# A change to a kernel

A Trainium2 kernel in raw Bass. Each change is traced through the code before it is run; then its result is given, and at the end why.

## The reference

~~~python
import numpy as np
import jax
import jax.numpy as jnp
def _softmax(x, axis=-1):
    return jax.nn.softmax(x, axis=axis)
def _gelu(x):
    return jax.nn.gelu(x, approximate=True)
def _silu(x):
    return jax.nn.silu(x)
def _sigmoid(x):
    return jax.nn.sigmoid(x)
def _layernorm(x, axis=-1, eps=1e-05):
    m = jnp.mean(x, axis=axis, keepdims=True)
    v = jnp.var(x, axis=axis, keepdims=True)
    return (x - m) / jnp.sqrt(v + eps)
def _scatter_add(tgt, idx, src, axis=0):
    return tgt.at[idx].add(src)
def _segment_sum(src, seg, n):
    return jax.ops.segment_sum(src, seg, n)
kernel_name = 'mk_gnn_preln_d2_gnn_r32_71ac7e'
def setup_inputs(seed: int=0):
    np.random.seed(seed)
    _w = jnp.asarray
    def _rec_inputs():
        import jax
        import jax.numpy as jnp
        _gk = jax.random.key(seed)
        x = -0.000202 + 1 * jax.random.normal(jax.random.fold_in(_gk, 1), (3125, 128), jnp.float32)
        _s = jax.random.randint(jax.random.fold_in(_gk, 2), (25000,), 0, 3125, jnp.int32)
        _d = jax.random.randint(jax.random.fold_in(_gk, 3), (25000,), 0, 3125, jnp.int32)
        _loop = jnp.arange(3125, dtype=jnp.int32)
        src = jnp.concatenate([_s, _d, _loop])
        dst = jnp.concatenate([_d, _s, _loop])
        _o = jnp.argsort(dst, stable=True)
        src = src[_o]
        dst = dst[_o]
        edge_attr_128 = 5.93493e-05 + 1.00006 * jax.random.normal(jax.random.fold_in(_gk, 11), (53125, 128), jnp.float32)
        return (x, src, dst, edge_attr_128)
    x, src, dst, edge_attr_128 = _rec_inputs()
    def _L0_gnn_setup():
        import jax, jax.numpy as jnp
        import numpy as np
        N_NODES = 50000
        def sage_conv(x, src, dst, Wl, bl, Wr, n_nodes):
            msg = x[src]
            summed = jax.ops.segment_sum(msg, dst, num_segments=n_nodes)
            ones = jnp.ones((src.shape[0], 1), dtype=x.dtype)
            cnt = jax.ops.segment_sum(ones, dst, num_segments=n_nodes)
            agg = summed / jnp.maximum(cnt, 1.0)
            return agg @ Wl.T + bl + x @ Wr.T
        key = jax.random.key(seed)
        ks = jax.random.split(key, 12)
        d = 128
        E = 25000
        x = jax.random.normal(ks[0], (N_NODES, d), dtype=jnp.float32)
        edge_index = jax.random.randint(ks[1], (2, E), 0, N_NODES, dtype=jnp.int64)
        s = 0.05
        mk = lambda k: jax.random.normal(k, (d, d), dtype=jnp.float32) * s
        return {'x': x, 'edge_index': edge_index, 'W1l': mk(ks[2]), 'b1': jnp.zeros((d,), jnp.float32), 'W1r': mk(ks[3]), 'W2l': mk(ks[4]), 'b2': jnp.zeros((d,), jnp.float32), 'W2r': mk(ks[5]), 'W3l': mk(ks[6]), 'b3': jnp.zeros((d,), jnp.float32), 'W3r': mk(ks[7])}
    _L0_gnn_all = _L0_gnn_setup()
    _L0_gnn_in = {k: v for k, v in _L0_gnn_all.items() if k in ('W1l', 'b1', 'W1r', 'W2l', 'b2', 'W2r', 'W3l', 'b3', 'W3r')}
    del _L0_gnn_all
    def _L1_gnn_setup():
        import jax, jax.numpy as jnp
        import numpy as np
        N = 50000
        E = 18750
        D = 128
        def _mlp(x, W1, b1, W2, b2):
            h = jax.nn.gelu(x @ W1 + b1, approximate=False)
            return h @ W2 + b2
        key = jax.random.key(seed)
        ks = jax.random.split(key, 12)
        s = 1.0 / np.sqrt(D)
        inp = {'x': jax.random.normal(ks[0], (N, D), dtype=jnp.float32), 'edge_index': jax.random.randint(ks[1], (2, E), 0, N, dtype=jnp.int64), 'edge_attr': jax.random.normal(ks[2], (E, D), dtype=jnp.float32), 'We1': jax.random.uniform(ks[3], (D, D), jnp.float32, -s, s), 'be1': jax.random.uniform(ks[4], (D,), jnp.float32, -s, s), 'We2': jax.random.uniform(ks[5], (D, D), jnp.float32, -s, s), 'be2': jax.random.uniform(ks[6], (D,), jnp.float32, -s, s), 'Wu1': jax.random.uniform(ks[7], (D, D), jnp.float32, -s, s), 'bu1': jax.random.uniform(ks[8], (D,), jnp.float32, -s, s), 'Wu2': jax.random.uniform(ks[9], (D, D), jnp.float32, -s, s), 'bu2': jax.random.uniform(ks[10], (D,), jnp.float32, -s, s), 'eps': jnp.zeros((1,), dtype=jnp.float32)}
        return inp
    _L1_gnn_all = _L1_gnn_setup()
    _L1_gnn_in = {k: v for k, v in _L1_gnn_all.items() if k in ('We1', 'be1', 'We2', 'be2', 'Wu1', 'bu1', 'Wu2', 'bu2', 'eps')}
    del _L1_gnn_all
    return {'x': x, 'src': src, 'dst': dst, 'edge_attr_128': edge_attr_128, 'L0_gnn_W1l': _L0_gnn_in['W1l'], 'L0_gnn_b1': _L0_gnn_in['b1'], 'L0_gnn_W1r': _L0_gnn_in['W1r'], 'L0_gnn_W2l': _L0_gnn_in['W2l'], 'L0_gnn_b2': _L0_gnn_in['b2'], 'L0_gnn_W2r': _L0_gnn_in['W2r'], 'L0_gnn_W3l': _L0_gnn_in['W3l'], 'L0_gnn_b3': _L0_gnn_in['b3'], 'L0_gnn_W3r': _L0_gnn_in['W3r'], 'L1_gnn_We1': _L1_gnn_in['We1'], 'L1_gnn_be1': _L1_gnn_in['be1'], 'L1_gnn_We2': _L1_gnn_in['We2'], 'L1_gnn_be2': _L1_gnn_in['be2'], 'L1_gnn_Wu1': _L1_gnn_in['Wu1'], 'L1_gnn_bu1': _L1_gnn_in['bu1'], 'L1_gnn_Wu2': _L1_gnn_in['Wu2'], 'L1_gnn_bu2': _L1_gnn_in['bu2'], 'L1_gnn_eps': _L1_gnn_in['eps']}
def reference(x, src, dst, edge_attr_128, L0_gnn_W1l, L0_gnn_b1, L0_gnn_W1r, L0_gnn_W2l, L0_gnn_b2, L0_gnn_W2r, L0_gnn_W3l, L0_gnn_b3, L0_gnn_W3r, L1_gnn_We1, L1_gnn_be1, L1_gnn_We2, L1_gnn_be2, L1_gnn_Wu1, L1_gnn_bu1, L1_gnn_Wu2, L1_gnn_bu2, L1_gnn_eps):
    import jax
    import jax.numpy as jnp
    def _L0_gnn_ref(x, edge_index, W1l, b1, W1r, W2l, b2, W2r, W3l, b3, W3r):
        import jax, jax.numpy as jnp
        import numpy as np
        N_NODES = 50000
        def sage_conv(x, src, dst, Wl, bl, Wr, n_nodes):
            msg = x[src]
            summed = jax.ops.segment_sum(msg, dst, num_segments=n_nodes)
            ones = jnp.ones((src.shape[0], 1), dtype=x.dtype)
            cnt = jax.ops.segment_sum(ones, dst, num_segments=n_nodes)
            agg = summed / jnp.maximum(cnt, 1.0)
            return agg @ Wl.T + bl + x @ Wr.T
        src, dst = (edge_index[0], edge_index[1])
        n = x.shape[0]
        h = jax.nn.relu(sage_conv(x, src, dst, W1l, b1, W1r, n))
        h = jax.nn.relu(sage_conv(h, src, dst, W2l, b2, W2r, n))
        return sage_conv(h, src, dst, W3l, b3, W3r, n)
    def _L1_gnn_ref(x, edge_index, edge_attr, We1, be1, We2, be2, Wu1, bu1, Wu2, bu2, eps):
        import jax, jax.numpy as jnp
        import numpy as np
        N = 50000
        E = 18750
        D = 128
        def _mlp(x, W1, b1, W2, b2):
            h = jax.nn.gelu(x @ W1 + b1, approximate=False)
            return h @ W2 + b2
        src, dst = (edge_index[0], edge_index[1])
        messages = _mlp(x[src] + edge_attr, We1, be1, We2, be2)
        aggregated = jax.ops.segment_sum(messages, dst, num_segments=x.shape[0])
        return _mlp((1.0 + eps) * x + aggregated, Wu1, bu1, Wu2, bu2)
    edge_index = jnp.stack([src, dst])
    h = jnp.maximum(_layernorm(x, axis=-1), 0.0)
    x = x + _L0_gnn_ref(h, edge_index, L0_gnn_W1l, L0_gnn_b1, L0_gnn_W1r, L0_gnn_W2l, L0_gnn_b2, L0_gnn_W2r, L0_gnn_W3l, L0_gnn_b3, L0_gnn_W3r)
    h = jnp.maximum(_layernorm(x, axis=-1), 0.0)
    x = x + _L1_gnn_ref(h, edge_index, edge_attr_128, L1_gnn_We1, L1_gnn_be1, L1_gnn_We2, L1_gnn_be2, L1_gnn_Wu1, L1_gnn_bu1, L1_gnn_Wu2, L1_gnn_bu2, L1_gnn_eps)
    return x
_drawn_inputs = setup_inputs
def setup_inputs(seed=0):
    import zlib
    import numpy as np
    out = dict(_drawn_inputs(seed))
    spreads = {'L0_gnn_b1': (0.0, 0.371), 'L0_gnn_b2': (0.0, 0.1), 'L0_gnn_b3': (0.0, 0.1)}
    factors = {'L1_gnn_bu1': 2.963}
    for name, (base, spread) in spreads.items():
        noise = np.random.default_rng([zlib.crc32(name.encode()), seed]).standard_normal(out[name].shape)
        drawn = base * np.exp(spread * noise) if base else spread * noise
        out[name] = jnp.asarray(drawn.astype(out[name].dtype))
    for name, factor in factors.items():
        out[name] = (out[name] * factor).astype(out[name].dtype)
    return out
~~~

## The kernel

This version passes the check below. Parts that the changes do not touch are left out, as marked.

~~~python
from contextlib import ExitStack
import numpy as np
import concourse.bass as bass
from concourse import mybir
ALU = mybir.AluOpType
ACT = mybir.ActivationFunctionType
AX = mybir.AxisListType
F32 = mybir.dt.float32
BF16 = mybir.dt.bfloat16
I32 = mybir.dt.int32
F16 = mybir.dt.float16
P = 128
D = 128
BANK = 512
EPS_LN = 1e-5
class Shapes:
    def __init__(self, n_nodes, n_edges):
        self.N, self.E = n_nodes, n_edges
        self.NP = 125
        self.NB = n_nodes // self.NP
        self.EP = 125
        self.TG = 5
        self.NG = n_edges // (self.EP * self.TG)
# ... lines 24 to 30 stand in the diff
        assert self.NT % self.DT == 1 and self.DG % 4 == 0
RING = 10
SB_RING = 5
PS_RING = 2
def semaphores(nc, ctx, prefix=""):
    taken = []
    def sem(name):
        taken.append(nc.alloc_semaphore(prefix + name))
        return taken[-1]
    def clear():
        nc.clear_and_free_semaphores(taken)
        nc.all_engine_barrier()
    ctx.callback(clear)
    return sem
def chunk(s, c):
    return min(BANK, s.N - c * BANK)
def gnn_kernel(nc, t, out):
    s = Shapes(t["x"].shape[0], t["src"].shape[0])
    table = nc.dram_tensor("table", (s.N, D), F32, kind="Internal").ap()
    counts = nc.dram_tensor("counts", (s.NB, s.N), F16, kind="Internal").ap()
    lists = {n: nc.dram_tensor("list_" + n, (P, s.NT + RING), dt, kind="Internal").ap()
             for n, dt in (("src_idx", I32), ("dst_abs", F32), ("dst_rel", F32))}
    engines = (nc.sync, nc.gpsimd, nc.scalar, nc.vector, nc.tensor)
    with ExitStack() as ctx:
# ... lines 55 to 59 left out
        k["ps"] = ctx.enter_context(nc.psum_tensor("ps", [P, 8 * BANK], F32))
        tensors(ctx, ident=([P, P], F32), hn=([P, s.NB * D], F32), spill=([1, 1], I32), starts=([1, s.NG], I32),
                eps1=([P, 1], F32), ones=([P, P], F32),
                **{n: ([P, D], F32) for n in ("W1l", "W1r", "W2l", "W2r", "W3l", "W3r")},
                **{n: ([1, D], F32) for n in ("b1", "b2", "b3")})
        with ExitStack() as first:
            tensors(first, x=([P, s.NB * D], F32), iota=([P, BANK], F32), iota16=([P, BANK], F16),
                    zeros=([P, BANK], BF16), src_idx=([P, s.NT + RING], I32), dst_abs=([P, s.NT], F32),
                    dst_rel=([P, s.NT], F32))
# ... lines 69 to 93 left out
        tensors(ctx, src_idx=([P, s.NT + RING], I32), dst_abs=([P, s.NT], F32), dst_rel=([P, s.NT], F32),
                iota=([P, BANK], F32), zeros=([P, BANK], BF16), cnt1=([1, s.N], F32), hT=([P, s.N], F32),
                aT=([P, s.N + s.W], F32), rcntT=([P, s.N], F32), x=([P, s.NB * D], F32),
# ... lines 97 to 100 left out
        def edges(kind, name):
            for first in range(0, s.CH, 4):
# ... lines 103 to 105 left out
                take_sums(nc, s, k, first, n)
        with nc.If(spill):
# ... lines 108 to 111 left out
            turn_rows(nc, s, k, table, None, "turn0")
            for layer in (1, 2, 3):
                edges("sage", f"sage{layer}")
                sage_nodes(nc, s, k, table, layer)
        with nc.Else():
            for e in engines:
                e.nop()
            count_row(nc, s, k, counts)
        residual(nc, s, k)
        layer_norm(nc, s, k, "ln1")
        turn_rows(nc, s, k, table, "We1", "turn3")
        with nc.If(spill):
            for e in engines:
                e.nop()
            edges("gine", "gine")
# ... lines 127 to 133 stand in the diff
        def sb(name, shape, dt=F32):
            return ctx.enter_context(nc.sbuf_tensor(name, shape, dt))
        sem = semaphores(nc, ctx)
        raw = {n: sb(n + "_raw", [P, D]) for n in ("W1l", "W1r", "W2l", "W2r", "W3l", "W3r")}
        ed = {n: sb(n + "_raw", [P, s.EP * s.TG], I32) for n in ("src", "dst")}
        srcf = sb("srcf", [P, s.EP * s.TG])
        dstf = sb("dstf", [P, s.EP * s.TG])
        relf = sb("relf", [P, s.EP * s.TG])
        col = sb("col", [P, 4])
        epst = sb("epst", [1, 1])
        viol = sb("viol", [1, 1])
        iota_i = sb("iota_i", [P, BANK], I32)
        loaded, small, turned, made, chain = sem("loaded"), sem("small"), sem("turned"), sem("made"), sem("chain")
        edges_in, x_in, ev = sem("edges_in"), sem("x_in"), sem("ev")
        G, T = s.NG, s.TG
        block = ctx.enter_context(nc.Block())
        @block.sync
        def _(sp):
            for n in ("src", "dst"):
                sp.dma_start(ed[n][0:G, :], t[n].rearrange("(g e) -> g e", g=G)).then_inc(edges_in, 16)
# ... lines 154 to 163 left out
        def _(pool):
            nc.gpsimd.iota(iota_i[:, :], pattern=[[1, BANK]], base=0, channel_multiplier=0).then_inc(made, 1)
            nc.gpsimd.memset(k["ident"][:, :], 0.0).then_inc(chain, 1)
            pool.wait_ge(chain, 1)
            nc.gpsimd.affine_select(out=k["ident"][:, :], in_=k["ident"][:, :], compare_op=ALU.not_equal,
                                    fill=1.0, base=0, pattern=[[-1, P]], channel_multiplier=1).then_inc(made, 1)
            nc.gpsimd.memset(k["ones"][:, :], 1.0).then_inc(made, 1)
            nc.gpsimd.memset(k["zeros"][:, :], 0.0).then_inc(made, 1)
        @block.vector
        def _(dve):
            n = [0]
            def step(ins):
                n[0] += 1
                ins.then_inc(ev, 1)
                dve.wait_ge(ev, n[0])
# ... lines 179 to 181 left out
            step(dve.tensor_copy(dstf[0:G, :], ed["dst"][0:G, :]))
# ... lines 183 to 191 left out
            step(dve.tensor_reduce(viol[0:1, :], k["ps"][0:1, 3 * BANK + G:3 * BANK + 2 * G], AX.X, ALU.max))
            step(dve.tensor_copy(k["spill"][0:1, :], viol[0:1, :]))
            dve.wait_ge(made, 1)
            step(dve.tensor_copy(k["iota"][:, :], iota_i[:, :]))
# ... lines 196 to 198 left out
                step(dve.tensor_copy(k[w][:, :], k["ps"][:, 4 * BANK + i * D:4 * BANK + (i + 1) * D]))
            step(dve.tensor_scalar(k["eps1"][:, :], k["ps"][:, 6 * BANK:6 * BANK + 1], 1.0, None, ALU.add))
        @block.tensor
        def _(pe):
# ... lines 203 to 209 left out
            pe.transpose(k["ps"][0:1, 3 * BANK + G:3 * BANK + 2 * G], col[0:G, 3:4],
                         k["ident"][0:G, 0:G]).then_inc(turned, 1)
# ... lines 212 to 217 left out
def layer_norm(nc, s, k, name):
    with ExitStack() as ctx:
        st = ctx.enter_context(nc.sbuf_tensor(name + "_st", [P, 4, s.NB], F32))
        sq = ctx.enter_context(nc.sbuf_tensor(name + "_sq", [P, s.NB, D], F32))
        sem = semaphores(nc, ctx, name)
        dn, rt = sem("_dn"), sem("_rt")
        block = ctx.enter_context(nc.Block())
# ... lines 225 to 230 left out
        def _(dve):
            n = [0]
            def step(ins):
                n[0] += 1
                ins.then_inc(dn, 1)
                dve.wait_ge(dn, n[0])
# ... lines 237 to 247 left out
        def _(act):
            act.wait_ge(dn, 6)
            act.activation(st[0:s.NP, 0, :], st[0:s.NP, 3, :], ACT.Sqrt).then_inc(rt, 1)
def turn_rows(nc, s, k, table, weight, name):
    with ExitStack() as ctx:
        sem = semaphores(nc, ctx, name)
        turned, kept, mixed, out_ready, stored = sem("t"), sem("k"), sem("m"), sem("o"), sem("s")
        g = ctx.enter_context(nc.sbuf_tensor(name + "_g", [P, s.NB, D], F32))
        block = ctx.enter_context(nc.Block())
# ... lines 257 to 259 left out
        def _(pe):
            for c in range(nch):
                for b in range(c * per, min(s.NB, (c + 1) * per)):
                    ins = pe.transpose(k["ps"][:, (c % 7) * BANK + (b % per) * D:(c % 7) * BANK + (b % per) * D + s.NP],
                                       k["hn"][0:s.NP, b * D:(b + 1) * D], k["ident"][0:s.NP, 0:s.NP])
                ins.then_inc(turned, 1)
            if weight:
                for b in range(s.NB):
# ... lines 268 to 273 left out
                    ins = pe.matmul(o, k["ones"][0:1, 0:s.NP], k["be1"][0:1, :], start=False, stop=True)
                    if b % per == per - 1 or b == s.NB - 1:
                        ins.then_inc(mixed, 1)
# ... lines 277 to 292 left out
        def _(sp):
            src = k["hn"][0:s.NP, :].rearrange("p (b d) -> p b d", d=D)
            if weight:
                src = g[0:s.NP, :, :]
                sp.wait_ge(out_ready, nch)
            sp.dma_start(table.rearrange("(b p) d -> p b d", p=s.NP), src).then_inc(stored, 16)
            sp.wait_ge(stored, 16)
def zero_sums(nc, s, k, n):
    with ExitStack() as ctx:
        block = ctx.enter_context(nc.Block())
        @block.tensor
        def _(pe):
            for c in range(n):
                pe.matmul(k["ps"][:, c * BANK:(c + 1) * BANK], k["zeros"][:, 0:P], k["zeros"][:, :],
                          start=True, stop=False, skip_group_check=True)
def take_sums(nc, s, k, first, n):
    with ExitStack() as ctx:
        block = ctx.enter_context(nc.Block())
        @block.vector
        def _(dve):
            for c in range(first, first + n):
                dve.tensor_copy(k["aT"][:, c * BANK:c * BANK + chunk(s, c)],
                                k["ps"][:, (c - first) * BANK:(c - first) * BANK + chunk(s, c)])
def tile_loop(eng, s, step):
    n = s.NT // RING
    with eng.Fori(0, n) as i:
        for j in range(RING):
            step(i, j)
    for j in range(s.NT - n * RING):
        step(n, j)
def ahead(s, i, j, d):
    if isinstance(i, int) and i * RING + j + d >= s.NT:
# ... lines 325 to 369 stand in the diff
                    ).then_inc(gathered[j], 16)
                tile_loop(pool, s, step)
        if gine:
            @block.sync
# ... lines 374 to 399 stand in the diff
                dve.tensor_copy(slot_idx[0:s.EP, 0:LEAD], k["src_idx"][0:s.EP, 0:LEAD]).then_inc(slot_ready, LEAD)
# ... lines 401 to 489 stand in the diff
                elif sage:
                    pe.wait_ge(gathered[j], (i + 1) * 16)
# ... lines 492 to 514 stand in the diff
        block = ctx.enter_context(nc.Block())
        @block.vector
        def _(dve):
            dve.tensor_copy(k["cnt1"][0:1, :], k["aT"][0:1, 0:s.N]).then_inc(done, 1)
            dve.wait_ge(done, 1)
            dve.tensor_scalar(k["aT"][:, 0:s.N], k["aT"][:, 0:s.N], 1.0, None, ALU.max).then_inc(done, 1)
            dve.wait_ge(done, 2)
            dve.reciprocal(k["rcntT"][:, :], k["aT"][:, 0:s.N]).then_inc(done, 1)
            dve.wait_ge(done, 3)
def sage_nodes(nc, s, k, table, layer):
    last = layer == 3
    with ExitStack() as ctx:
        sem = semaphores(nc, ctx, f"nodes{layer}_")
        mean_ready, mixed, new_ready, turned, rows_ready, stored = (
            sem("mean_ready"), sem("mixed"), sem("new_ready"), sem("turned"), sem("rows_ready"), sem("stored"))
        block = ctx.enter_context(nc.Block())
        per = BANK // D
        nq = -(-s.NB // per)
        def cols(name, c):
            return k[name][:, c * BANK:c * BANK + chunk(s, c)]
        @block.vector
        def _(dve):
            for c in range(s.CH):
                dve.tensor_tensor(cols("aT", c), cols("aT", c), cols("rcntT", c), ALU.mult).then_inc(mean_ready, 1)
            for q in range(nq):
                nb = min(per, s.NB - q * per)
                dve.wait_ge(turned, q + 1)
                src = k["ps"][0:s.NP, q * BANK:q * BANK + nb * D]
                dve.tensor_copy(k["hn"][0:s.NP, q * BANK:q * BANK + nb * D], src).then_inc(rows_ready, 1)
        @block.tensor
        def _(pe):
            for c in range(s.CH):
                pe.wait_ge(mean_ready, c + 1)
                pe.matmul(cols("ps", c), k[f"W{layer}l"][:, :], cols("aT", c), start=True, stop=False)
                pe.matmul(cols("ps", c), k[f"W{layer}r"][:, :], cols("hT", c), start=False, stop=True).then_inc(mixed, 1)
            pe.wait_ge(new_ready, s.CH)
            for q in range(nq):
                for b in range(q * per, min(s.NB, (q + 1) * per)):
                    ins = pe.transpose(k["ps"][0:s.NP, b * D:(b + 1) * D], k["hT"][:, b * s.NP:(b + 1) * s.NP], k["ident"][:, :])
                ins.then_inc(turned, 1)
        @block.scalar
        def _(act):
            for c in range(s.CH):
                act.wait_ge(mixed, c + 1)
                act.activation(cols("hT", c), cols("ps", c), ACT.Identity if last else ACT.Relu,
                               bias=k[f"b{layer}c"][:, 0:1]).then_inc(new_ready, 1)
        if not last:
            @block.sync
            def _(sp):
                sp.wait_ge(rows_ready, nq)
                sp.dma_start(table.rearrange("(b p) d -> p b d", p=s.NP), k["hn"][0:s.NP, :].rearrange("p (b d) -> p b d", d=D)).then_inc(stored, 16)
                sp.wait_ge(stored, 16)
def gine_nodes(nc, s, k, out):
    with ExitStack() as ctx:
        sem = semaphores(nc, ctx, "gine_nodes_")
        msg_mixed, u_ready, v_mixed, v_ready, y_mixed, y_ready, stored = (
            sem("msg_mixed"), sem("u_ready"), sem("v_mixed"), sem("v_ready"), sem("y_mixed"),
            sem("y_ready"), sem("stored"))
        block = ctx.enter_context(nc.Block())
# ... lines 574 to 578 left out
        def _(dve):
            for c in range(s.CH):
                dve.wait_ge(msg_mixed, c + 1)
                dve.scalar_tensor_tensor(out=cols("rcntT", c), in0=cols("hT", c), scalar=k["eps1"][:, 0:1],
                                         in1=cols("ps", c), op0=ALU.mult, op1=ALU.add).then_inc(u_ready, 1)
            for q in range(nq):
                w = min(per, s.NB - q * per) * D
                dve.wait_ge(y_mixed, q + 1)
                dve.tensor_tensor(k["x"][0:s.NP, q * BANK:q * BANK + w], k["x"][0:s.NP, q * BANK:q * BANK + w],
                                  k["ps"][0:s.NP, q * BANK:q * BANK + w], ALU.add).then_inc(y_ready, 1)
        @block.tensor
        def _(pe):
# ... lines 591 to 598 left out
            for q in range(nq):
                for b in range(q * per, min(s.NB, (q + 1) * per)):
                    o = k["ps"][0:s.NP, b * D:(b + 1) * D]
                    pe.matmul(o, k["hT"][:, b * s.NP:(b + 1) * s.NP], k["Wu2"][:, :], start=True, stop=False)
                    ins = pe.matmul(o, k["ones"][0:1, 0:s.NP], k["bu2"][0:1, :], start=False, stop=True)
                ins.then_inc(y_mixed, 1)
        @block.scalar
        def _(act):
            for c in range(s.CH):
                act.wait_ge(v_mixed, c + 1)
                act.activation(cols("hT", c), cols("ps", c), ACT.Gelu, bias=k["bu1"][:, 0:1]).then_inc(v_ready, 1)
        @block.sync
        def _(sp):
            sp.wait_ge(y_ready, nq)
            sp.dma_start(out.rearrange("(b p) d -> p b d", p=s.NP),
                         k["x"][0:s.NP, :].rearrange("p (b d) -> p b d", d=D)).then_inc(stored, 16)
            sp.wait_ge(stored, 16)
def save_lists(nc, s, k, lists):
    with ExitStack() as ctx:
        stored = semaphores(nc, ctx)("lists_stored")
        block = ctx.enter_context(nc.Block())
        @block.sync
        def _(sp):
            sp.dma_start(lists["src_idx"][:, :], k["src_idx"][:, :]).then_inc(stored, 16)
            for n in ("dst_abs", "dst_rel"):
                sp.dma_start(lists[n][0:s.EP, 0:s.NT], k[n][0:s.EP, :]).then_inc(stored, 16)
            sp.wait_ge(stored, 48)
def load_second(nc, s, t, k, lists):
    with ExitStack() as ctx:
        sem = semaphores(nc, ctx)
        loaded, made = sem("second_loaded"), sem("second_made")
        iota_i = ctx.enter_context(nc.sbuf_tensor("iota_i2", [P, BANK], I32))
        block = ctx.enter_context(nc.Block())
# ... lines 632 to 647 left out
        def _(pool):
            nc.gpsimd.iota(iota_i[:, :], pattern=[[1, BANK]], base=0, channel_multiplier=0).then_inc(made, 1)
            nc.gpsimd.memset(k["zeros"][:, :], 0.0)
            pool.wait_ge(made, 1)
            nc.gpsimd.tensor_copy(k["iota"][:, :], iota_i[:, :])
def residual(nc, s, k):
    with ExitStack() as ctx:
        block = ctx.enter_context(nc.Block())
        @block.vector
        def _(dve):
            dve.tensor_tensor(k["x"][0:s.NP, :], k["x"][0:s.NP, :], k["hn"][0:s.NP, :], ALU.add)
def dense_keys(nc, s, t, k):
    main, half, tail = s.DG // 2, s.EP * s.DT, s.EP
    with ExitStack() as ctx:
        def sb(name, shape, dt=F32):
            return ctx.enter_context(nc.sbuf_tensor("dk_" + name, shape, dt))
        sem = semaphores(nc, ctx, "dk_")
# ... lines 665 to 675 left out
        block = ctx.enter_context(nc.Block())
        ps = k["ps"]
        n_main = [0]
        @block.sync
        def _(sp):
            for n in ("src", "dst"):
                sp.dma_start(raw[n, "m"][:, :], t[n][0:main * 2 * half].rearrange("(g e) -> g e", g=main)
                             ).then_inc(loaded, 16)
                sp.dma_start(raw[n, "t"][:, :], t[n][main * 2 * half:s.E].rearrange("(a e) -> a e", a=1)
                             ).then_inc(loaded, 16)
        @block.vector
        def _(dve):
            def step(ins):
                n_main[0] += 1
                ins.then_inc(ev, 1)
                dve.wait_ge(ev, n_main[0])
            dve.wait_ge(loaded, 64)
            for part, groups in (("m", 2), ("t", 1)):
                src, dst, qi, q, r, fix, key = (w[n, part][:, :] for n in ("src", "dst", "qi", "q", "r", "fix", "key"))
                step(dve.tensor_copy(src, raw["src", part][:, :]))
                step(dve.tensor_copy(dst, raw["dst", part][:, :]))
# ... lines 697 to 726 left out
            G = s.DG
# ... lines 728 to 753 left out
        def _(pe):
# ... lines 755 to 762 left out
            for q in range(4):
                ins = pe.transpose(ps[0:1, 3 * BANK + q * main:3 * BANK + (q + 1) * main], ends["m"][:, q:q + 1],
# ... lines 765 to 769 left out
def build_adjacency(nc, s, k):
    U = 4
    CREDIT = U - 1
    EVEN = s.NP + s.NP % 2
    cols = s.NB * s.DW
    G = s.DG
    with ExitStack() as ctx:
        sem = semaphores(nc, ctx, "adj_")
        keys = ctx.enter_context(nc.sbuf_tensor("key_onehot", [P, U, s.DT, cols], F16))
        lows = ctx.enter_context(nc.sbuf_tensor("low_onehot", [P, U, s.DT, P], F16))
        nexts = ctx.enter_context(nc.sbuf_tensor("next_onehot", [P, U, s.DT, s.NB], F16))
        iota_i = ctx.enter_context(nc.sbuf_tensor("iota_i3", [P, BANK], I32))
        iota = ctx.enter_context(nc.sbuf_tensor("iota_16", [P, BANK], F16))
        made, onehots, summed, kept = sem("made"), sem("onehots"), sem("summed"), sem("kept")
        block = ctx.enter_context(nc.Block())
# ... lines 785 to 796 left out
        def _(pool):
            pool.iota(iota_i[:, :], pattern=[[1, BANK]], base=0, channel_multiplier=0).then_inc(made, 1)
            pool.wait_ge(made, 1)
            pool.tensor_copy(iota[:, :], iota_i[:, :]).then_inc(made, 1)
            pool.memset(lows[:, :, :, EVEN:P - 1], 0.0)
            pool.memset(lows[:, :, :, P - 1:P], 1.0).then_inc(made, 1)
# ... lines 803 to 824 left out
        def _(pe):
            pe.sem_inc(summed, CREDIT)
            def group(i, gg):
# ... lines 828 to 835 left out
                if not alone:
                    for j in range(s.DT):
                        ins = pe.matmul(k["ps"][:, bank(gg):bank(gg) + s.NB], lows[0:s.EP, (gg - 1) % U, j, :],
# ... lines 839 to 852 left out
def dense_counts(nc, s, k, counts):
    with ExitStack() as ctx:
        sem = semaphores(nc, ctx, "dc_")
        c16 = ctx.enter_context(nc.sbuf_tensor("c16", [s.NB, s.N], F16))
        one16 = ctx.enter_context(nc.sbuf_tensor("one16", [s.NB, 1], F16))
        stored, loaded, made, done = sem("stored"), sem("loaded"), sem("made"), sem("done")
        block = ctx.enter_context(nc.Block())
        @block.sync
        def _(sp):
            sp.dma_start(counts.rearrange("(a b) n -> a b n", a=1), k["adj"][P - 1:P, :, 0:s.N]).then_inc(stored, 16)
            sp.wait_ge(stored, 16)
            sp.dma_start(c16[:, :], counts).then_inc(loaded, 16)
        @block.vector
        def _(dve):
            dve.memset(one16[:, :], 1.0).then_inc(made, 1)
            dve.wait_ge(done, 1)
            dve.tensor_scalar(k["rcnt"][0:s.NP, :], k["ps"][0:s.NP, 0:s.NB], 1.0, None, ALU.max).then_inc(made, 1)
            dve.wait_ge(made, 2)
            dve.reciprocal(k["rcnt"][0:s.NP, :], k["rcnt"][0:s.NP, :])
        @block.tensor
        def _(pe):
            pe.wait_ge(made, 1)
            pe.wait_ge(loaded, 16)
            for b in range(s.NB):
                ins = pe.matmul(k["ps"][0:s.NP, b:b + 1], c16[:, b * s.NP:(b + 1) * s.NP], one16[:, :],
                                start=True, stop=True)
            ins.then_inc(done, 1)
def count_row(nc, s, k, counts):
    with ExitStack() as ctx:
        sem = semaphores(nc, ctx, "cr_")
        c16 = ctx.enter_context(nc.sbuf_tensor("c16r", [s.NB, s.N], F16))
        one16 = ctx.enter_context(nc.sbuf_tensor("one16r", [s.NB, 1], F16))
        loaded, made, done = sem("loaded"), sem("made"), sem("done")
        block = ctx.enter_context(nc.Block())
        @block.sync
        def _(sp):
            sp.dma_start(c16[:, :], counts).then_inc(loaded, 16)
        @block.vector
        def _(dve):
            dve.memset(one16[:, :], 1.0).then_inc(made, 1)
            for c in range(s.CH):
                dve.wait_ge(done, c + 1)
                dve.tensor_copy(k["cnt1"][0:1, c * BANK:c * BANK + chunk(s, c)],
                                k["ps"][0:1, c * BANK:c * BANK + chunk(s, c)])
        @block.tensor
        def _(pe):
            pe.wait_ge(made, 1)
            pe.wait_ge(loaded, 16)
            for c in range(s.CH):
                pe.matmul(k["ps"][0:1, c * BANK:c * BANK + chunk(s, c)], one16[:, :],
                          c16[:, c * BANK:c * BANK + chunk(s, c)], start=True, stop=True).then_inc(done, 1)
def dense_layers(nc, s, k):
# ... lines 905 to 907 left out
    with ExitStack() as ctx:
        def sb(name, shape, dt=F32):
            return ctx.enter_context(nc.sbuf_tensor(name, shape, dt))
        sem = semaphores(nc, ctx, "dl_")
        parts = sb("parts", [P, 3, s.NB, D], BF16)
        root = sb("root", [P, s.NB * D])
        turn = sb("turn", [P, per * s.NP])
# ... lines 915 to 919 left out
        block = ctx.enter_context(nc.Block())
        ps = k["ps"]
        D_BANK, O_BANK, T_BANK, R_BANK = (0, 1), 2, 3, 4
        def blocks(q):
            return min(per, s.NB - q * per)
        def rows(a, q):
# ... lines 926 to 931 left out
        def _(pe):
            def stage_o(l, q):
# ... lines 934 to 937 left out
                for j in range(blocks(q)):
                    ins = pe.matmul(ps[0:s.NP, O_BANK * BANK + j * D:O_BANK * BANK + (j + 1) * D],
                                    turn[:, j * s.NP:(j + 1) * s.NP], k[f"W{l}l"][:, :], start=True, stop=True)
                ins.then_inc(o_ready, 1)
            def stage_t(l, q):
# ... lines 943 to 947 left out
                for j in range(blocks(q)):
                    b = q * per + j
                    ins = pe.transpose(ps[:, T_BANK * BANK + j * s.NP:T_BANK * BANK + (j + 1) * s.NP],
                                       k["hn"][0:s.NP, b * D:(b + 1) * D], k["ident"][0:s.NP, 0:s.NP])
                ins.then_inc(t_ready, 1)
            def stage_r(l, q):
# ... lines 954 to 957 left out
                for j in range(blocks(q)):
                    o = ps[0:s.NP, R_BANK * BANK + j * D:R_BANK * BANK + (j + 1) * D]
                    pe.matmul(o, turn[:, j * s.NP:(j + 1) * s.NP], k[f"W{l + 1}r"][:, :], start=True, stop=False)
                    ins = pe.matmul(o, k["ones"][0:1, 0:s.NP], k[f"b{l + 1}"][0:1, :], start=False, stop=True)
# ... lines 962 to 973 left out
            for l in range(1, L + 1):
                for q in range(NQ):
# ... lines 976 to 979 left out
                    for b in range(s.NB):
# ... lines 981 to 984 left out
                        for i in range(3):
                            ins = pe.matmul(ps[:, D_BANK[n % 2] * BANK:D_BANK[n % 2] * BANK + width],
                                            parts[0:s.NP, i, b, :], k["adj"][0:s.NP, b, q * per * s.NP:q * per * s.NP + width],
                                            start=b == 0 and i == 0, stop=b == s.NB - 1 and i == 2)
                    ins.then_inc(summed, 1)
            stage_o(L, NQ - 1)
        @block.scalar
        def _(act):
# ... lines 993 to 1001 left out
            def split_high(l, q):
# ... lines 1003 to 1005 left out
                act.copy(part(0, q), rows(k["hn"], q)).then_inc(high, 1)
# ... lines 1007 to 1026 left out
        def _(dve):
# ... lines 1028 to 1032 left out
            def split_rest(l, q):
# ... lines 1034 to 1037 left out
                dve.tensor_tensor(rest_rows(q), rows(k["hn"], q), part(0, q), ALU.subtract).then_inc(rest1, 1)
# ... lines 1039 to 1042 left out
            for l in range(1, L + 1):
                for q in range(NQ):
# ... lines 1045 to 1051 left out
                    for j in range(blocks(q)):
                        b = q * per + j
                        ins = dve.scalar_tensor_tensor(
# ... lines 1055 to 1058 left out
                    if l == L:
                        ins.then_inc(h_ready, 1)
                        continue
                    ins.then_inc(scaled, 1)
                    count[0] += 1
                    dve.wait_ge(scaled, count[0])
                    dve.tensor_scalar(rows(k["hn"], q), rows(k["hn"], q), 0.0, None, ALU.max).then_inc(h_ready, 1)
# ... lines 1066 to 1072 left out
        def _(pool):
            for l in range(L):
                for q in range(NQ):
                    n = l * NQ + q
                    pool.wait_ge(rest1, n + 1)
                    pool.tensor_copy(part(1, q), rest_rows(q)).then_inc(mid, 1)
                    pool.wait_ge(mid, n + 1)
                    pool.tensor_tensor(part(2, q), rest_rows(q), part(1, q), ALU.subtract).then_inc(low, 1)
INPUTS = ("x", "src", "dst", "edge_attr_128", "L0_gnn_W1l", "L0_gnn_b1", "L0_gnn_W1r", "L0_gnn_W2l", "L0_gnn_b2",
          "L0_gnn_W2r", "L0_gnn_W3l", "L0_gnn_b3", "L0_gnn_W3r", "L1_gnn_We1", "L1_gnn_be1", "L1_gnn_We2",
          "L1_gnn_be2", "L1_gnn_Wu1", "L1_gnn_bu1", "L1_gnn_Wu2", "L1_gnn_bu2", "L1_gnn_eps")
def kernel(**inputs):
    import concourse.bacc as bacc
    from concourse.bass_utils import run_bass_kernel_spmd
    nc = bacc.Bacc("TRN2", target_bir_lowering=False, num_devices=1)
# ... lines 1088 to 1093 stand in the diff
    gnn_kernel(nc, t, out)
    r = run_bass_kernel_spmd(nc, [arrays], core_ids=[0])
    return r.results[0]["out"]
~~~

## The check

Each version is built for the chip and then run in the instruction-level simulator with its race detector on. The run must end, and the outputs must be finite and agree with the reference within bounds. A version can fail by a data race, a semaphore race, a deadlock, NaN or inf, wrong values, a read of memory that it has not written, or a refusal by the build. The simulator fills memory that was never written with NaN and refuses most reads of bytes that still belong to an earlier tile.

## Change 1, to the kernel above

~~~diff
--- before.py
+++ after.py
@@ -24,7 +24,7 @@
         self.NT = self.NG * self.TG
         assert self.NP * self.NB == n_nodes and self.NT * self.EP == n_edges and self.NG % 2 == 1
         self.CH = -(-n_nodes // BANK)
-        self.W = 128
+        self.W = 48
         self.DT = 2
         self.DG = self.NT // self.DT
         self.DW = BANK // self.NB
@@ -127,7 +127,7 @@
         with nc.Else():
             for e in engines:
                 e.nop()
-            edge_pass(nc, s, t, k, table, "gine", None, "ginew")
+            window_pass(nc, s, t, k, table)
         gine_nodes(nc, s, k, out)
 def prepare(nc, s, t, k):
     with ExitStack() as ctx:
@@ -325,45 +325,38 @@
         return None
     return (i, j + d) if j + d < RING else (i + 1, j + d - RING)
 def edge_pass(nc, s, t, k, table, kind, chunks, name):
-    windowed = chunks is None
-    first, n_ch = chunks or (0, 0)
-    W = s.W if windowed else sum(chunk(s, first + c) for c in range(n_ch))
+    first, n_ch = chunks
+    W = sum(chunk(s, first + c) for c in range(n_ch))
     gine, sage = kind == "gine", kind == "sage"
     R, Z = SB_RING, PS_RING
-    OR = R if windowed else 1
-    LEAD = RING - OR
+    LEAD = RING - 1
     TC = s.TG + 1
-    dst = k["dst_rel"] if windowed else k["dst_abs"]
+    dst = k["dst_abs"]
     with ExitStack() as ctx:
         def sb(n, shape, dt=F32):
             return ctx.enter_context(nc.sbuf_tensor(name + n, shape, dt))
         sem = semaphores(nc, ctx, name)
-        onehot = sb("_oh", [P, OR, W])
-        oh_ready, agg_done, added = sem("_oh_ready"), sem("_agg_done"), sem("_added")
+        onehot = sb("_oh", [P, W])
+        oh_ready, agg_done = sem("_oh_ready"), sem("_agg_done")
         if kind != "count":
             rows = sb("_rows", [P, RING, D])
             slot_idx = sb("_idx", [P, RING], I32)
-            slot_ready, started = sem("_slot_ready"), sem("_started")
+            slot_ready = sem("_slot_ready")
             gathered = [sem(f"_gathered{j}") for j in range(RING)]
         if gine:
-            ea = sb("_ea", [P, 2, s.TG * D])
-            eaT = sb("_eaT", [P, R, P])
+            ea = sb("_ea", [P, 2, s.TG * s.EP])
             pre = sb("_pre", [P, R, D])
             msg = sb("_msg", [P, R, D])
             ea_in = [sem(f"_ea_in{h}") for h in range(2)]
-            eaT_ps, eaT_ready = sem("_eaT_ps"), sem("_eaT_ready")
             z_ready, pre_ready, msg_ready = sem("_z_ready"), sem("_pre_ready"), sem("_msg_ready")
         def z_ps(j):
             return k["ps"][0:s.EP, (6 + j % Z) * BANK:(6 + j % Z) * BANK + D]
-        def t_ps(j):
-            return k["ps"][:, (4 + j % Z) * BANK:(4 + j % Z) * BANK + s.EP]
         block = ctx.enter_context(nc.Block())
         if kind != "count":
             @block.gpsimd
             def _(pool):
                 def step(i, j):
                     pool.wait_ge(slot_ready, i * RING + j + 1)
-                    pool.sem_inc(started, 1)
                     pool.indirect_dma_start(
                         out=rows[0:s.EP, j, :], out_offset=None, in_=table,
                         in_offset=bass.IndirectOffsetOnAxis(ap=slot_idx[0:s.EP, j:j + 1], axis=0),
@@ -374,26 +367,15 @@
             def _(sp):
                 def load(i, h):
                     g = i * 2 + h
-                    sp.wait_ge(eaT_ps, g * s.TG + 1)
-                    sp.dma_start(ea[0:s.EP, h, :],
-                                 t["edge_attr_128"][bass.ds(g * (s.EP * s.TG), s.EP * s.TG), :].rearrange(
-                                     "(p j) d -> p (j d)", j=s.TG)).then_inc(ea_in[h], 16)
+                    sp.wait_ge(z_ready, g * s.TG + 1)
+                    sp.dma_start(ea[:, h, :], t["edge_attr_T"][bass.ds(g * P, P), :]).then_inc(ea_in[h], 16)
                 with sp.Fori(0, s.NG // 2) as i:
                     for h in range(2):
                         load(i, h)
                 load(s.NG // 2, 0)
         @block.vector
         def _(dve):
-            dve.sem_inc(oh_ready, OR)
-            if windowed:
-                dve.memset(k["aT"][:, :], 0.0).then_inc(added, 2)
-            def add_window(i, h):
-                g = 2 * i + h
-                base = dve.value_load(k["starts"][0:1, bass.ds(g, 1)], min_val=0, max_val=s.N - 1)
-                window = k["aT"][:, bass.ds(base, s.W)]
-                dve.wait_ge(agg_done, (g + 1) * s.TG + OR)
-                dve.wait_ge(added, g + 2)
-                dve.tensor_tensor(window, window, k["ps"][:, h * BANK:h * BANK + s.W], ALU.add).then_inc(added, 1)
+            dve.sem_inc(oh_ready, 1)
             if gine:
                 dve.sem_inc(pre_ready, R)
             if kind != "count":
@@ -401,89 +383,52 @@
             def step(i, j):
                 tt = i * RING + j
                 dve.wait_ge(agg_done, tt + 1)
-                if windowed:
-                    dve.tensor_scalar(onehot[0:s.EP, j % OR, :], k["iota"][0:s.EP, 0:W], dst[0:s.EP, bass.ds(tt, 1)],
-                                      None, ALU.is_equal).then_inc(oh_ready, 1)
-                else:
-                    for c in range(n_ch):
-                        w = chunk(s, first + c)
-                        ins = dve.tensor_scalar(onehot[0:s.EP, 0, c * BANK:c * BANK + w], k["iota"][0:s.EP, 0:w],
-                                                float((first + c) * BANK), dst[0:s.EP, bass.ds(tt, 1)],
-                                                ALU.add, ALU.is_equal)
-                    ins.then_inc(oh_ready, 1)
+                for c in range(n_ch):
+                    w = chunk(s, first + c)
+                    ins = dve.tensor_scalar(onehot[0:s.EP, c * BANK:c * BANK + w], k["iota"][0:s.EP, 0:w],
+                                            float((first + c) * BANK), dst[0:s.EP, bass.ds(tt, 1)],
+                                            ALU.add, ALU.is_equal)
+                ins.then_inc(oh_ready, 1)
                 if kind != "count":
                     q = (j + LEAD) % RING
                     dve.tensor_copy(slot_idx[0:s.EP, q:q + 1],
                                     k["src_idx"][0:s.EP, bass.ds(tt + LEAD, 1)]).then_inc(slot_ready, 1)
                 if gine:
-                    dve.wait_ge(z_ready, tt + 1 + Z)
+                    dve.wait_ge(z_ready, tt + 1 + TC)
                     dve.wait_ge(gathered[j], (i + 1) * 16)
                     dve.wait_ge(msg_ready, tt + 1)
                     dve.tensor_tensor(pre[0:s.EP, j % R, :], z_ps(j), rows[0:s.EP, j, :],
                                       ALU.add).then_inc(pre_ready, 1)
-                if windowed and j == s.TG + 3:
-                    add_window(i, 0)
-            if not windowed:
-                tile_loop(dve, s, step)
-            else:
-                n = s.NT // RING
-                with dve.Fori(0, n) as i:
-                    for j in range(RING):
-                        step(i, j)
-                    add_window(i, 1)
-                for j in range(s.NT - n * RING):
-                    step(n, j)
-                add_window(n, 0)
+            tile_loop(dve, s, step)
         if gine:
             @block.scalar
             def _(act):
-                act.sem_inc(eaT_ready, R)
                 act.sem_inc(msg_ready, R)
-                def turn_out(i, j):
-                    tt = i * RING + j
-                    act.wait_ge(eaT_ps, tt + 1 + TC)
-                    act.copy(eaT[:, j % R, 0:s.EP], t_ps(j)).then_inc(eaT_ready, 1)
                 def step(i, j):
                     tt = i * RING + j
                     act.wait_ge(pre_ready, tt + 1 + R)
                     act.wait_ge(agg_done, tt + 1)
                     act.activation(msg[0:s.EP, j % R, :], pre[0:s.EP, j % R, :], ACT.Gelu).then_inc(msg_ready, 1)
-                    a = ahead(s, i, j, 3)
-                    if a:
-                        turn_out(*a)
-                for j in range(3):
-                    turn_out(0, j)
                 tile_loop(act, s, step)
         @block.tensor
         def _(pe):
-            pe.sem_inc(agg_done, OR)
+            pe.sem_inc(agg_done, 1)
             if gine:
-                pe.sem_inc(eaT_ps, TC)
-                pe.sem_inc(z_ready, Z)
-            def turn(i, j):
+                pe.sem_inc(z_ready, TC)
+            def mix(i, j):
                 tt = i * RING + j
                 if j % s.TG == 0:
                     pe.wait_ge(ea_in[j // s.TG], (i + 1) * 16)
-                pe.wait_ge(eaT_ready, tt + 1 + R - Z)
-                pe.transpose(t_ps(j), ea[0:s.EP, j // s.TG, (j % s.TG) * D:(j % s.TG + 1) * D],
-                             k["ident"][0:s.EP, 0:s.EP]).then_inc(eaT_ps, 1)
-            def mix(i, j):
-                tt = i * RING + j
-                pe.wait_ge(eaT_ready, tt + 1 + R)
                 pe.wait_ge(pre_ready, tt + 1 + R - Z)
-                pe.matmul(z_ps(j), eaT[:, j % R, 0:s.EP], k["We1"][:, :], start=True, stop=True).then_inc(z_ready, 1)
+                pe.matmul(z_ps(j), ea[:, j // s.TG, (j % s.TG) * s.EP:(j % s.TG + 1) * s.EP], k["We1"][:, :],
+                          start=True, stop=True).then_inc(z_ready, 1)
             def step(i, j):
                 tt = i * RING + j
                 if gine:
-                    a = ahead(s, i, j, 3)
-                    if a:
-                        turn(*a)
-                    a = ahead(s, i, j, 2)
+                    a = ahead(s, i, j, 1)
                     if a:
                         mix(*a)
-                if windowed and j % s.TG == 0:
-                    pe.wait_ge(added, 2 * i + j // s.TG + 1)
-                pe.wait_ge(oh_ready, tt + 1 + OR)
+                pe.wait_ge(oh_ready, tt + 2)
                 if gine:
                     pe.wait_ge(msg_ready, tt + 1 + R)
                     message = msg[0:s.EP, j % R, :]
@@ -492,23 +437,117 @@
                     message = rows[0:s.EP, j, :]
                 else:
                     message = k["ones"][0:s.EP, :]
-                if windowed:
-                    h = j // s.TG
-                    ins = pe.matmul(k["ps"][:, h * BANK:h * BANK + s.W], message, onehot[0:s.EP, j % OR, :],
-                                    start=j % s.TG == 0, stop=j % s.TG == s.TG - 1)
-                else:
-                    for c in range(n_ch):
-                        w = chunk(s, first + c)
-                        ins = pe.matmul(k["ps"][:, c * BANK:c * BANK + w], message,
-                                        onehot[0:s.EP, j % OR, c * BANK:c * BANK + w],
-                                        start=False, stop=False, skip_group_check=True)
+                for c in range(n_ch):
+                    w = chunk(s, first + c)
+                    ins = pe.matmul(k["ps"][:, c * BANK:c * BANK + w], message, onehot[0:s.EP, c * BANK:c * BANK + w],
+                                    start=False, stop=False, skip_group_check=True)
                 ins.then_inc(agg_done, 1)
             if gine:
-                for j in range(3):
-                    turn(0, j)
-                for j in range(2):
-                    mix(0, j)
+                mix(0, 0)
             tile_loop(pe, s, step)
+def window_pass(nc, s, t, k, table):
+    T, G, EP, W = s.TG, s.NG, s.EP, s.W
+    EA, RW, ZS, PM, OH, AG = 4, 4, 3, 3, 3, 2
+    AHEAD = 2
+    with ExitStack() as ctx:
+        def sb(n, shape, dt=F32):
+            return ctx.enter_context(nc.sbuf_tensor("w_" + n, shape, dt))
+        sem = semaphores(nc, ctx, "w_")
+        ea = sb("ea", [P, EA, T * EP])
+        rows = sb("rows", [P, RW, T * D])
+        pre = sb("pre", [P, PM, T * D])
+        msg = sb("msg", [P, PM, T * D])
+        onehot = sb("oh", [P, OH, T, W])
+        ea_in = [sem(f"ea_in{i}") for i in range(EA)]
+        gathered = [sem(f"gathered{i}") for i in range(RW)]
+        z_ready, pre_ready, msg_ready = sem("z_ready"), sem("pre_ready"), sem("msg_ready")
+        oh_ready, agg_done, added = sem("oh_ready"), sem("agg_done"), sem("added")
+        ps = k["ps"]
+        def z_ps(g, j):
+            o = (g % ZS) * 2 * BANK + j * D
+            return ps[0:EP, o:o + D]
+        def z_group(g):
+            o = (g % ZS) * 2 * BANK
+            return ps[0:EP, o:o + T * D]
+        def agg_ps(g):
+            o = (2 * ZS + g % AG) * BANK
+            return ps[:, o:o + W]
+        block = ctx.enter_context(nc.Block())
+        @block.gpsimd
+        def _(pool):
+            for g in range(G):
+                for j in range(T):
+                    if j == 0 and g >= RW:
+                        pool.wait_ge(pre_ready, g - RW + 1)
+                    pool.indirect_dma_start(
+                        out=rows[0:EP, g % RW, j * D:(j + 1) * D], out_offset=None, in_=table,
+                        in_offset=bass.IndirectOffsetOnAxis(ap=k["src_idx"][0:EP, g * T + j:g * T + j + 1], axis=0),
+                    ).then_inc(gathered[g % RW], 16)
+        @block.sync
+        def _(sp):
+            for g in range(G):
+                if g >= EA:
+                    sp.wait_ge(z_ready, g - EA + 1)
+                sp.dma_start(ea[:, g % EA, :], t["edge_attr_T"][g * P:(g + 1) * P, :]).then_inc(ea_in[g % EA], 16)
+        @block.vector
+        def _(dve):
+            dve.memset(k["aT"][:, :], 0.0).then_inc(added, 1)
+            def onehots(g):
+                if g >= OH:
+                    dve.wait_ge(agg_done, g - OH + 1)
+                for j in range(T):
+                    ins = dve.tensor_scalar(onehot[0:EP, g % OH, j, :], k["iota"][0:EP, 0:W],
+                                            k["dst_rel"][0:EP, g * T + j:g * T + j + 1], None, ALU.is_equal)
+                ins.then_inc(oh_ready, 1)
+            def add_window(g):
+                base = dve.value_load(k["starts"][0:1, g:g + 1], min_val=0, max_val=s.N - 1)
+                window = k["aT"][:, bass.ds(base, W)]
+                dve.wait_ge(agg_done, g + 1)
+                dve.wait_ge(added, g + 1)
+                dve.tensor_tensor(window, window, agg_ps(g), ALU.add).then_inc(added, 1)
+            onehots(0)
+            onehots(1)
+            for g in range(G):
+                dve.wait_ge(z_ready, g + 1)
+                dve.wait_ge(gathered[g % RW], 16 * T * (g // RW + 1))
+                if g >= PM:
+                    dve.wait_ge(msg_ready, g - PM + 1)
+                dve.tensor_tensor(pre[0:EP, g % PM, :], z_group(g), rows[0:EP, g % RW, :],
+                                  ALU.add).then_inc(pre_ready, 1)
+                if g + 2 < G:
+                    onehots(g + 2)
+                if g >= 1:
+                    add_window(g - 1)
+            add_window(G - 1)
+        @block.scalar
+        def _(act):
+            for g in range(G):
+                act.wait_ge(pre_ready, g + 1)
+                if g >= PM:
+                    act.wait_ge(agg_done, g - PM + 1)
+                act.activation(msg[0:EP, g % PM, :], pre[0:EP, g % PM, :], ACT.Gelu).then_inc(msg_ready, 1)
+        @block.tensor
+        def _(pe):
+            def mix(g):
+                pe.wait_ge(ea_in[g % EA], 16 * (g // EA + 1))
+                if g >= ZS:
+                    pe.wait_ge(pre_ready, g - ZS + 1)
+                for j in range(T):
+                    ins = pe.matmul(z_ps(g, j), ea[:, g % EA, j * EP:(j + 1) * EP], k["We1"][:, :], start=True, stop=True)
+                ins.then_inc(z_ready, 1)
+            for g in range(AHEAD):
+                mix(g)
+            for g in range(G):
+                if g + AHEAD < G:
+                    mix(g + AHEAD)
+                pe.wait_ge(oh_ready, g + 1)
+                pe.wait_ge(msg_ready, g + 1)
+                if g >= AG:
+                    pe.wait_ge(added, g - AG + 2)
+                for j in range(T):
+                    ins = pe.matmul(agg_ps(g), msg[0:EP, g % PM, j * D:(j + 1) * D], onehot[0:EP, g % OH, j, :],
+                                    start=j == 0, stop=j == T - 1)
+                ins.then_inc(agg_done, 1)
 def take_counts(nc, s, k):
     with ExitStack() as ctx:
         done = semaphores(nc, ctx)("counts_done")
@@ -1088,6 +1127,9 @@
     arrays, t = {}, {}
     for name in INPUTS:
         a = np.ascontiguousarray(inputs[name])
+        if name == "edge_attr_128":
+            name = "edge_attr_T"
+            a = np.ascontiguousarray(a.reshape(-1, 625, D).transpose(0, 2, 1).reshape(-1, 625))
         arrays["in_" + name] = a
         t[name] = nc.dram_tensor("in_" + name, a.shape, mybir.dt.from_np(a.dtype), kind="ExternalInput").ap()
     out = nc.dram_tensor("out", inputs["x"].shape, F32, kind="ExternalOutput").ap()
~~~

### Trace

1. The diff, hunk by hunk:
 - `self.W` goes from 128 to 48. This touches the width of `aT` (`s.N + s.W`), the windows, and the spill test in `prepare`.
 - The non-spill GINE call becomes `window_pass(nc, s, t, k, table)`.
 - `edge_pass` loses its windowed arm. `onehot` is `[P, W]`, `ea` is `[P, 2, 625]`, and `eaT`, `t_ps`, `added`, `started`, `eaT_ps` and `eaT_ready` go. `z_ready` is seeded with TC = 6.
 - Its sync, vector, scalar and tensor blocks now read `t["edge_attr_T"]` directly as the stationary operand.
 - `window_pass` is new. It has buffers `ea`, `rows`, `pre`, `msg`, `oh`, eight per-slot DMA semaphores and six others. Banks 0-5 hold z and banks 6-7 hold the sums.
 - The host turns `edge_attr_128` into `edge_attr_T`.

2. Sizes. N = 3125 and E = 53125, so NB = 25, NG = 85 and NT = 425. The host array goes (85, 625, 128) to (85, 128, 625) to (10880, 625). The slice `[g*P:(g+1)*P, :]` is 128 × 625, and g = 84 ends at row 10880, which is in bounds. `ea[:, g % EA, :]` is 128 × 625, so the shapes match. In the printed lines, every reader of the old name was rewritten.

3. W = 48. Does every group fit? The mean degree is 17, so 625 sorted edges span about 37 nodes, with a spread of a node or two. 48 leaves room, and a violation would set `spill`. The width test is in left-out lines. The largest base is 3124, and 3124 + 48 = 3172 against an `aT` width of 3173. This closes in bounds.

4. Space. `ea` 10000 + `rows` 10240 + `pre` 7680 + `msg` 7680 + `oh` 2880 = 38480 bytes per partition. The old windowed buffers were about 20.5 KB. The printed tensors alive beside it come to about 95 KB, with three declaration lines left out. That is not near 208 KiB.

5. PSUM. `z_ps(g, j)` starts at `(g % 3) * 1024 + j * 128`. For j = 0..3 it lies in the first bank of the pair, and j = 4 starts exactly at column 512, in the second. No matmul crosses a bank. `z_group` reads 640 columns over both banks. `agg_ps` uses banks 6 and 7, 48 columns each. Each z matmul has `start=True, stop=True`, so clearing bits in the bank leaves earlier data intact, as the Trainium skill's PSUM page says. A sum group has its bank to itself until `j == T - 1`.

6. Legality. The z matmul has K = 128, 125 stationary columns and 128 moving columns. Output starts at partition 0 with 125 rows, the width of `z_ps`. The sum matmul has K = 125, M = 128, N = 48. DVE's add takes one PSUM input (`z_group` or `agg_ps`) and one SBUF input. ACT reads and writes SBUF. These operands fit.

7. Gathers. For slot 0, g = 0 adds five increments of 16, and DVE waits `16 * T * (g // RW + 1)` = 80. That is the full total, so partial completions cannot satisfy it. The group g = 4 gathers are issued only after `pre_ready` ≥ 1, which follows DVE's wait for 80 and its read. At g = 84, slot 0, the wait is 80 × 22 = 1760, and groups 0, 4, ..., 84 number 22. This closes. The indices come straight from `k["src_idx"]`, which is not rewritten here, so dropping `slot_ready` loses nothing.

8. Edge attribute loads. `ea_in[0]` is 16 for g = 0. The load for g = 4 waits `z_ready` ≥ 1, incremented by the last matmul of mix(0). The skill's tensor page says matmuls complete in program order, so all five reads are done. PE's wait for g = 4 is 32. This closes.

9. The PE/DVE/ACT cycle.
 - Start: PE runs mix(0) and mix(1), then mix(2) with no pre wait. DVE makes one-hots 0 and 1, then pre(0), then `onehots(2)`, which has no wait. ACT makes msg(0) and PE sums group 0.
 - g = 1: PE's mix(3) waits `pre_ready` ≥ 1. DVE does pre(1), `onehots(3)` waits `agg_done` ≥ 1, and `add_window(0)` waits `agg_done` ≥ 1 and `added` ≥ 1, then raises `added` to 2.
 - g = 2: PE waits `added` ≥ 2 before reusing bank 6, which is met by `add_window(0)`.
 - g = 40: mix(42) waits `pre_ready` ≥ 40, `onehots(42)` waits `agg_done` ≥ 40, and PE waits `added` ≥ 40, given by `add_window(38)`, which DVE issues at g = 39. No wait points forward.
 - g = 84: no mix and no one-hot. `add_window(83)` runs, then `add_window(84)` waits `agg_done` ≥ 85.
 No deadlock appears.

10. Buffer reuse. `pre` slot g waits `msg_ready` ≥ g − 2, so ACT has read group g − 3. `msg` waits `agg_done` ≥ g − 2, and one-hots wait the same count for their own group. Same-engine overlap on `aT` is closed by `dve.wait_ge(added, g + 1)`. Each z slot is rewritten after `pre_ready` ≥ g − 2. PE writes and DVE reads are in separate banks or ordered. No race is found.

11. Does tile column j of the new `ea` hold the same edges as tile g*5 + j of the lists? The old load was `"(p j) d -> p (j d)", j=s.TG` and tile j was `ea[0:s.EP, h, j*D:(j+1)*D]`. So partition p of tile j held edge g*625 + 5p + j. The old code added that row's z to `rows[p]`, gathered through `src_idx[p, 5g + j]`. For the passing kernel to be right, that entry must be the source of edge 625g + 5p + j. The lines of `prepare` that build the lists are left out, but the diff does not change them.

12. The new host line `a.reshape(-1, 625, D).transpose(0, 2, 1)` puts edge 625g + e in column e, with no interleave. The stationary slice `ea[:, g % EA, j * EP:(j + 1) * EP]` takes columns 125j..125j+124. So z row p is for edge 625g + 125j + p. For g = 0, j = 0, p = 1 the attribute is edge 1's, while the gathered row and `dst_rel` are edge 5's. For j = 1, p = 0 it is edge 125 against edge 1. Only positions with 125j + p = 5p + j agree, that is 124j = 4p, or p = 31j: five of 625.

13. Could the sum hide it? Messages are Gelu of h[src] @ We1 plus attribute @ We1, so pairing matters. The attributes are independent normals, and a destination's 17 or so edges take attributes from elsewhere in the group, mostly of other nodes. The GINE term changes by the size of its random part and reaches `out` through two matmuls and a residual. All values stay finite. `edge_pass`'s spill arm uses the same slice `(j % s.TG) * s.EP`, so it has the same mismatch.

14. Weighing: synchronisation, PSUM placement, bounds and space close. The pairing fault is present on every schedule and in either branch, and nothing stops the run earlier. The forecast is finite but wrong outputs.

Verdict before the run: it gives wrong values (chance of passing: 5 in 100).

### Result

The version gave wrong values.

~~~text
output 0 (3125, 128): relative error 2.214e-01 (under 2e-2 is asked for); farthest at (1918, 43): -0.3921473026275635 for 1.1812118291854858
~~~

## Trying a fix

Steps 11 and 12 found this fault. The relative error of 2.214e-01 on output 0 and the finite miss at (1918, 43) fit attributes paired with other edges' rows. The host line must emit column 125j + p from edge 5p + j, which mends both arms at once.

~~~diff
--- before.py
+++ after.py
@@ -1130,5 +1130,5 @@
         if name == "edge_attr_128":
             name = "edge_attr_T"
-            a = np.ascontiguousarray(a.reshape(-1, 625, D).transpose(0, 2, 1).reshape(-1, 625))
+            a = np.ascontiguousarray(a.reshape(-1, 125, 5, D).transpose(0, 3, 2, 1).reshape(-1, 625))
         arrays["in_" + name] = a
         t[name] = nc.dram_tensor("in_" + name, a.shape, mybir.dt.from_np(a.dtype), kind="ExternalInput").ap()
~~~

The new order takes (85, 125, 5, 128) to (85, 128, 5, 125), so column 125j + p carries edge 5p + j, the edge of `rows` and `dst_rel` at partition p of tile j. The shape stays (10880, 625), so loads, waits and space are unchanged. The remaining risk is a value fault hidden by the first, such as the 48-column window or the left-out test of it. The trace's other counts close, so a pass is likely. Chance of passing: 93 in 100.

The patched version passed the check.

The pass confirms that the new column order cures the pairing and adds no wait; nothing of the change is given up. The patched version was not run on a chip. The cause's "The host line must emit" is too strong: a slice of `ea` taking every fifth column from j, in both arms, would also serve. With `spill` clear, as step 3 expects, `edge_pass`'s "gine" arm does not run, so that arm's cure rests on reading.

## Why change 1 failed

Both operands of one elementwise add must name the same edge in each row. The rule comes from the code: `rows` and `dst_rel` follow lists that the change left alone. Before it, the load `"(p j) d -> p (j d)", j=s.TG` set the attributes in that same order. The permutation is made on the host before any engine runs, so a chip would compute the same wrong messages (not run).

The trace in hindsight. Steps 11 and 12 decided it. Step 11 rests on the left-out list lines of `prepare`; the pass of the patched version, which restores 5p + j, settles that doubt.

Step 1 is false in that the four blocks of `edge_pass` "now read `t["edge_attr_T"]` directly": only the sync block names it, in the DMA into `ea`, and only the tensor block reads `ea`, as the stationary operand. Nothing later rests on that sentence.

Step 4 is false in "come to about 95 KB": the printed tensors alive beside the pass sum to 89984 bytes, about 90 KB, with W at 48. Its 38480 bytes recount correctly, and room remains.

The waits of steps 7 to 10 recount, and the patched version leaves `window_pass` as it is. Step 3 leans on left-out lines for the spill test. Step 13's "two matmuls" is one short when counted from the Gelu messages that it names: the reference applies We2, Wu1 and Wu2 after them, with a second Gelu between the last two. The forecast does not rest on that count.

To carry over. When a layout change moves from a device rearrange such as `"(p j) d -> p (j d)"` to a host transpose, write the item index on both sides as a formula in the tile j and the row p, and compare it with the index lists that were left alone. A single pair can agree by chance: here 125j + p and 5p + j are equal at p = 31j, which includes the first row of the first tile.
